# A change to a kernel

A Trainium2 kernel in raw Bass. Each change is traced through the code before it is run; then its result is given, and at the end why.

## The inputs

From the reference program:

~~~python
kernel_name = 'mk_conv_preact_d2_conv_nchw384_r4_25cd39'
_drawn_inputs = setup_inputs
def setup_inputs(seed: int=0):
    np.random.seed(seed)
    _w = jnp.asarray
    def _rec_inputs():
        import jax
        import jax.numpy as jnp
        _gk = jax.random.key(seed)
        x = -0.0002221 + 1 * jax.random.normal(jax.random.fold_in(_gk, 1), (16, 96, 16, 16), jnp.float32)
        return x
    x = _rec_inputs()
    def _L0_conv_setup():
        import jax, jax.numpy as jnp
        import numpy as np
        from jax import lax
        NUM_HEADS = 8
        EPS = 1e-12
        def _l2norm(t):
            n = jnp.sqrt(jnp.sum(t * t, axis=-1, keepdims=True))
            return t / jnp.maximum(n, EPS)
        key = jax.random.key(seed)
        k1, k2, k3, k4 = jax.random.split(key, 4)
        b, c, h, w = (16, 96, 16, 16)
        x = jax.random.normal(k1, (b, c, h, w), dtype=jnp.float32)
        w_qkv = jax.random.normal(k2, (3 * c, c), dtype=jnp.float32) * (1.0 / np.sqrt(c))
        w_dw = jax.random.normal(k3, (3 * c, 1, 3, 3), dtype=jnp.float32) * (1.0 / 3.0)
        w_proj = jax.random.normal(k4, (c, c), dtype=jnp.float32) * (1.0 / np.sqrt(c))
        temperature = jnp.ones((1, NUM_HEADS, 1, 1), dtype=jnp.float32)
        return {'x': x, 'w_qkv': w_qkv, 'w_dw': w_dw, 'w_proj': w_proj, 'temperature': temperature}
    _L0_conv_all = _L0_conv_setup()
    _L0_conv_in = {k: v for k, v in _L0_conv_all.items() if k in ('w_qkv', 'w_dw', 'w_proj', 'temperature')}
    del _L0_conv_all
    def _L1_conv_setup():
        import jax, jax.numpy as jnp
        import numpy as np
        B, C, H, W = (32, 96, 28, 28)
        E, HID, K = (4, 96, 2)
        key = jax.random.key(seed)
        ks = jax.random.split(key, 5)
        x = jax.random.normal(ks[0], (B, C, H, W), jnp.float32)
        gate_w = jax.random.normal(ks[1], (C, E), jnp.float32) * 0.02
        gate_b = jnp.zeros((E,), jnp.float32)
        w1 = jax.random.normal(ks[2], (E, HID, C), jnp.float32) * 0.02
        b1 = jnp.zeros((E, HID), jnp.float32)
        w2 = jax.random.normal(ks[3], (E, C, HID), jnp.float32) * 0.02
        b2 = jnp.zeros((E, C), jnp.float32)
        return {'x': x, 'gate_w': gate_w, 'gate_b': gate_b, 'w1': w1, 'b1': b1, 'w2': w2, 'b2': b2}
    _L1_conv_all = _L1_conv_setup()
    _L1_conv_in = {k: v for k, v in _L1_conv_all.items() if k in ('gate_w', 'gate_b', 'w1', 'b1', 'w2', 'b2')}
    del _L1_conv_all
    return {'x': x, 'L0_conv_w_qkv': _L0_conv_in['w_qkv'], 'L0_conv_w_dw': _L0_conv_in['w_dw'], 'L0_conv_w_proj': _L0_conv_in['w_proj'], 'L0_conv_temperature': _L0_conv_in['temperature'], 'L1_conv_gate_w': _L1_conv_in['gate_w'], 'L1_conv_gate_b': _L1_conv_in['gate_b'], 'L1_conv_w1': _L1_conv_in['w1'], 'L1_conv_b1': _L1_conv_in['b1'], 'L1_conv_w2': _L1_conv_in['w2'], 'L1_conv_b2': _L1_conv_in['b2']}
def setup_inputs(seed=0):
    import zlib
    import numpy as np
    out = dict(_drawn_inputs(seed))
    spreads = {'L0_conv_temperature': (1.0, 0.6),
     'L1_conv_gate_b': (0.0, 0.8),
     'L1_conv_b1': (0.0, 0.335),
     'L1_conv_b2': (0.0, 0.1)}
    factors = {'L1_conv_gate_w': 8.0}
    for name, (base, spread) in spreads.items():
        noise = np.random.default_rng([zlib.crc32(name.encode()), seed]).standard_normal(out[name].shape)
        drawn = base * np.exp(spread * noise) if base else spread * noise
        out[name] = jnp.asarray(drawn.astype(out[name].dtype))
    for name, factor in factors.items():
        out[name] = (out[name] * factor).astype(out[name].dtype)
    return out
~~~

## The kernel

This version passes the check below. Parts that the changes do not touch are left out, as marked.

~~~python
from contextlib import ExitStack
import concourse.bass as bass
from concourse import mybir
ALU = mybir.AluOpType
ACT = mybir.ActivationFunctionType
AX = mybir.AxisListType
F32 = mybir.dt.float32
F16 = mybir.dt.float16
BF16 = mybir.dt.bfloat16
B, C, H, W = 16, 96, 16, 16
HW = H * W
PAIRS = B // 2
T = 2 * HW
TILES = T // 128
TAPS = 9
# ... lines 16 to 18 left out
EXPERTS = 4
ED = EXPERTS * C
MT = ED // 128
QK = 2 * C
GN_EPS = 1e-5
L2_EPS = 1e-12
# ... lines 25 to 31 stand in the diff
VROWS = 2 * H + 1
PLAIN = 3
PACKS = 6
CONSTS = [("ident", 128), ("avg", C), ("dev", C), ("head", C), ("slot", D), ("tri", 16),
          ("sel", 2), ("part", 3)]
# ... lines 37 to 42 left out
def build(nc, x, w_qkv, w_dw, w_proj, temperature, gate_w, gate_b, w1, b1, w2, b2, consts, out):
    ctx = ExitStack()
    with ctx:
        def sb(name, shape, dt=F32):
            return ctx.enter_context(nc.sbuf_tensor(name, shape, dt))
        def sem(name):
            return ctx.enter_context(nc.semaphore(name))
        cst = sb("cst", [128, CONST_W])
        def const(name, parts):
            a, b = CONST_AT[name]
            return cst[0:parts, a:b]
# ... lines 54 to 66 left out
        ones = sb("ones", [128, 128])
        minus_half = sb("minus_half", [C, 4])
# ... lines 69 to 89 left out
        w2T = sb("w2T", [128, MT, C])
# ... lines 91 to 111 left out
        norm2 = sb("norm2", [C, 4])
        rnorm = sb("rnorm", [C, 4])
# ... lines 114 to 125 left out
        xn2 = [sb(f"xn2_{p}", [C, T]) for p in range(2)]
        xn2_hi = [sb(f"xn2_hi{p}", [C, T], F16) for p in range(2)]
        xn2_lo = [sb(f"xn2_lo{p}", [C, T], F16) for p in range(2)]
# ... lines 129 to 134 stand in the diff
        g_sum = sb("g_sum", [128, NT])
        g_rec = sb("g_rec", [128, NT])
# ... lines 137 to 146 stand in the diff
        top_exp = sb("top_exp", [128, NT])
        top_den = sb("top_den", [128, NT])
        top_w = sb("top_w", [128, 2, NT])
        tw_hi = sb("tw_hi", [128, 2, NT], BF16)
        tw_rest = sb("tw_rest", [128, 2, NT])
        tw_mid = sb("tw_mid", [128, 2, NT], BF16)
        tw_lo = sb("tw_lo", [128, 2, NT], BF16)
        u_tok = sb("u_tok", [128, NT, U], BF16)
        ident_bf = sb("ident_bf", [128, 128], BF16)
        u_sb = sb("u_sb", [U, B * HW], BF16)
        on_rows = sb("on_rows", [U, 2 * EXPERTS])
        on_cols = sb("on_cols", [EXPERTS, U])
        spread0 = sb("spread0", [U, EXPERTS, C])
        spread = sb("spread", [U, ED], BF16)
        bias_hi = sb("bias_hi", [U, C], BF16)
# ... lines 162 to 169 stand in the diff
        bank = [ctx.enter_context(nc.psum_tensor(f"bank{n}", [128, 512], F32)) for n in range(8)]
        qk_ps = bank[0:2]
        v_ps = bank[2]
        sc_ps = bank[3]
        small_ps = bank[4]
# ... lines 175 to 180 stand in the diff
        in_dw = sem("in_dw")
        in_late = sem("in_late")
        in_x = [sem(f"in_x{i}") for i in range(3)]
# ... lines 184 to 217 left out
        v_taken = sem("v_taken")
# ... lines 219 to 221 left out
        qk_taken = sem("qk_taken")
        gram_done = sem("gram_done")
        gram_taken = sem("gram_taken")
        norm2_ready = sem("norm2_ready")
        rnorm_ready = sem("rnorm_ready")
# ... lines 227 to 229 left out
        rk_taken = sem("rk_taken")
# ... lines 231 to 236 left out
        x1_done = sem("x1_done")
# ... lines 238 to 240 left out
        xn2_lo_ready = sem("xn2_lo_ready")
        gate_done = sem("gate_done")
        logit_free = sem("logit_free")
# ... lines 244 to 249 stand in the diff
        count_done = sem("count_done")
        on_cols_ready = sem("on_cols_ready")
        bias_done = sem("bias_done")
        spread_ready = sem("spread_ready")
        bias_ready = sem("bias_ready")
        u_ready = sem("u_ready")
        uT_done = sem("uT_done")
        u_taken = sem("u_taken")
        coef_done = sem("coef_done")
        mixed_done = sem("mixed_done")
        y_done = sem("y_done")
# ... lines 261 to 264 left out
        def wait(eng, s, value):
            if not isinstance(value, int) or value > 0:
                eng.wait_ge(s, value)
        def wait_apart(eng, s, value):
# ... lines 269 to 274 stand in the diff
            return t[0:C, dx, :, 1:H + 1, :]
        def window(t, half, dy):
            r = 8 * half + dy
# ... lines 278 to 289 left out
        def v_window(dy, dx):
            at = (1 + dy) * VP + 1 + dx
# ... lines 292 to 345 left out
        def _(eng):
# ... lines 347 to 360 left out
            def take_v(i):
# ... lines 362 to 367 left out
                eng.copy(grid, v_ps[0:C, :].rearrange("c (b h w) -> c b h w", b=2, w=W)).then_inc(v_taken, 1)
            def centre_tap(i, par):
                eng.wait_ge(v_taken, i + 1)
# ... lines 371 to 375 left out
            def take_qk(i, b):
                eng.wait_ge(tile_done, TILES * i + 2 * b + 2)
                wait(eng, gram_done, i)
                src = qk_ps[b][:, 0:2 * QK].rearrange("p (t o) -> p t o", t=2)
                eng.copy(qk_sb[:, 2 * b:2 * b + 2, :], src)
                eng.activation(qk_sq[:, 2 * b:2 * b + 2, :], src, ACT.Square).then_inc(qk_taken, 1)
            def relu(m, lo, hi):
                for n in range(lo, hi):
# ... lines 384 to 389 stand in the diff
                eng.activation(dev2[:, :], small_ps[0:C, DEVI:DEVI + 4], ACT.Square).then_inc(dev_ready, 1)
# ... lines 391 to 396 stand in the diff
                    for b in range(2):
                        a = eng.activation(xs[q][:, b * HW:(b + 1) * HW], x_sb[:, i + 1, b * HW:(b + 1) * HW],
# ... lines 399 to 405 left out
                    eng.copy(inner(x_a[q], 1), src).then_inc(hi_mid, 1)
# ... lines 407 to 409 left out
                    eng.copy(inner(x_a[q], 2)[:, :, :, 0:W - 1], src[:, :, :, 1:W]).then_inc(hi_ready, 1)
                if att:
                    eng.wait_ge(sc_ready, i)
                    eng.activation(sc_exp[:, :, :], sc_in[:, :, :], ACT.Exp).then_inc(exp_ready, 1)
# ... lines 414 to 425 left out
                if moe:
                    eng.wait_ge(norm_done, i + 2)
                    wait(eng, hid_free, MT * (i - 4) + MT + 3)
# ... lines 429 to 434 left out
                if moe:
                    xn2_half(1).then_inc(xn2_ready, 1)
                    eng.wait_ge(xn2_ready, i - 1)
                    eng.copy(xn2_hi[par][:, :], xn2[par][:, :]).then_inc(xn2_hi_ready, 1)
                if conv:
# ... lines 440 to 457 stand in the diff
            eng.memset(minus_half[:, :], -0.5).then_inc(ones_set, 1)
            eng.memset(x_sb[:, PAIRS, :], 0.0).then_inc(ones_set, 1)
# ... lines 460 to 468 left out
            eng.memset(ones[:, :], 1.0).then_inc(ones_set, 1)
            def low_parts(i, q):
                wait_apart(eng, hi_mid, i + 2)
# ... lines 472 to 488 stand in the diff
                    wait_apart(eng, xn2_hi_ready, i - 1)
# ... lines 490 to 495 stand in the diff
                eng.wait_ge(prep, 5)
                for s in range(3):
                    to = sc_ps[0:C, s * C:(s + 1) * C] if s < 2 else v_ps[0:C, 0:C]
                    mm = eng.transpose(to, wqkv_scaled[:, s, :], const("ident", C)[:, 0:C])
                mm.then_inc(wT_ready, 1)
            def prepare_late():
                eng.wait_ge(w1_step, 4)
                eng.transpose(out_ps[0:C, 0:C], wproj_sb[:, :], const("ident", C)[:, 0:C])
                for m in range(MT):
                    eng.transpose(hid_ps[1][0:C, m * 128:(m + 1) * 128], w1_scaled[:, m, :], const("ident", 128))
                    mm = eng.transpose(hid_ps[2][:, m * C:(m + 1) * C], w2_sb[:, m * 128:(m + 1) * 128],
                                       const("ident", C)[:, 0:C])
                mm.then_inc(late_T, 1)
            def conv_taps(i, par, n, first, last):
                b, half = n // 2, n % 2
                if half == 0 and first == 0:
                    wait(eng, qk_taken, 2 * i + b - 1)
                ps = qk_ps[b][:, half * QK:(half + 1) * QK]
                if isinstance(i, int) and i == 0 and n < PLAIN:
                    if n == 0 and first == 0:
                        eng.wait_ge(lo_ready, 1)
                    for t in range(first, last):
# ... lines 518 to 524 left out
                        mm = eng.matmul(ps, lo, w_a[0:C, t, :], start=False, stop=(t == TAPS - 1),
                                        skip_group_check=True)
                else:
# ... lines 528 to 532 left out
                    for t in range(first, last):
# ... lines 534 to 536 left out
                        mm = eng.matmul(ps, window(x_b[par][:, dx, b], half, dy), w_b[:, t, :], start=False,
                                        stop=False, skip_group_check=True)
                        if dx == 2:
                            mm = eng.matmul(ps, window(x_c[par][:, b], half, dy), w_c[:, dy, :], start=False,
# ... lines 541 to 573 left out
            def norms(i):
# ... lines 575 to 577 left out
                for b in range(2):
                    for kind in range(2):
                        at = SQ + 2 * kind + b
                        mm = eng.matmul(sc_ps[0:C, at:at + 1], sq_sum[:, b, kind * C:(kind + 1) * C],
# ... lines 582 to 587 left out
            def mix_heads(i):
# ... lines 589 to 592 left out
                for b in range(2):
                    mm = eng.matmul(small_ps[0:C, MIX + b * C:MIX + (b + 1) * C], attn[:, b, :], wprojT[:, :],
                                    start=True, stop=True)
                mm.then_inc(mix_done, 1)
            def apply_mix(i, par):
# ... lines 598 to 600 left out
                for b in range(2):
                    mm = eng.matmul(out_ps[0:C, b * HW:(b + 1) * HW], mix_sb[:, b, :],
# ... lines 603 to 605 left out
            def gate(i, par, att):
# ... lines 607 to 611 left out
                for t in range(TILES):
                    mm = eng.matmul(small_ps[:, LOGIT + 4 * t:LOGIT + 4 * t + 4], xn2[par][:, t * 128:(t + 1) * 128],
                                    gate_w_sb[:, :], start=True, stop=True)
                mm.then_inc(gate_done, 1)
            def first(m, par, lo, hi, v_count):
                for n in range(lo, hi):
                    eng.wait_ge(hid_free, MT * m + n + 1)
                    if n == 0:
                        if isinstance(m, int) and m == 0:
                            eng.wait_ge(w1_step, 5)
                        wait(eng, v_taken, v_count)
                        eng.wait_ge(xn2_lo_ready, m + 1)
                    ps = hid_ps[n][:, :]
                    eng.matmul(ps, w1_hi[:, n, :], xn2_hi[par][:, :], start=True, stop=False)
                    eng.matmul(ps, w1_lo[:, n, :], xn2_hi[par][:, :], start=False, stop=False)
                    eng.matmul(ps, w1_hi[:, n, :], xn2_lo[par][:, :], start=False, stop=True).then_inc(hid_done, 1)
            def turn(i, par, nxt, conv, att, moe, hid):
# ... lines 629 to 637 left out
                if att:
                    norms(i)
                norm_vars(i)
                if conv:
# ... lines 642 to 649 stand in the diff
                if isinstance(i, int) and i == -1:
# ... lines 651 to 688 stand in the diff
                    eng.matmul(bank[m][:, :], spread[:, m * 128:(m + 1) * 128], u_sb[:, bass.ts(i, T)],
                               start=True, stop=True).then_inc(coef_done, 1)
# ... lines 691 to 710 stand in the diff
                coefs(2 * k + 2)
                second(2 * k + 1, 1)
            coefs(PAIRS - 1)
            second(PAIRS - 2, 0)
            second(PAIRS - 1, 1)
        @block.vector
        def _(eng):
            eng.sem_inc(logit_free, 1)
# ... lines 719 to 758 left out
            def prep_w1():
# ... lines 760 to 767 left out
                eng.reciprocal(w1_scale[:, :], w1_row_max[:, :]).then_inc(w1_step, 1)
# ... lines 769 to 772 left out
            def prep_late():
# ... lines 774 to 777 left out
                eng.tensor_tensor(floors[:, :, :], floors[:, :, :], floors[:, :, :], ALU.mult).then_inc(floors_set, 1)
                eng.tensor_tensor(temp_own[:, :], temp_all[:, :],
                                  const("head", C).rearrange("p (h e) -> p h e", e=D)[:, :, 0], ALU.mult)\
                   .then_inc(temp_ready, 1)
                eng.wait_ge(temp_ready, 1)
# ... lines 783 to 788 stand in the diff
                s.then_inc(x_stats_done, 1)
            def x1_stats(j):
                wait_apart(eng, x1_done, j + 1)
# ... lines 792 to 794 left out
            def channel_means(i, nxt, moe):
                if nxt:
                    wait_apart(eng, x_stats_done, i + 2)
                if moe:
                    wait_apart(eng, x1_stats_done, i - 1)
# ... lines 800 to 805 stand in the diff
                if att:
                    taps(a, q, 6, 7)
                eng.wait_ge(mv_ready, i + 2)
                eng.wait_ge(dev_ready, i + 2)
                eng.tensor_tensor(var_dev[:, :], mv[:, :, 1], dev2[:, :], ALU.add).then_inc(vd_ready, 1)
                if att:
                    taps(a, q, 7, 8)
                if isinstance(i, int) and i == 1:
                    prep_late()
                    eng.wait_ge(late_set, 1)
                    eng.tensor_tensor(w1_lo[:, :, :], hid_ps[1][0:C, 0:ED].rearrange("p (m d) -> p m d", m=MT),
                                      w1_hi[:, :, :], ALU.subtract).then_inc(w1_step, 1)
                if att:
                    eng.wait_ge(gram_done, i)
                    eng.tensor_tensor(norm2[:, :], sc_ps[0:C, SQ:SQ + 4], floors[:, :, :].rearrange("p k b -> p (k b)"),
                                      ALU.max).then_inc(norm2_ready, 1)
                    eng.tensor_tensor(masked[:, :, :], sc_ps[0:C, 0:2 * C].rearrange("p (b e) -> p b e", b=2),
                                      const("head", C).unsqueeze(1).broadcast_to([C, 2, C]), ALU.mult)\
                       .then_inc(sm_step, 1)
                    eng.wait_ge(sm_step, SM * a + 1)
                    eng.tensor_reduce(picked[:, :, :], masked[:, :, :].rearrange("p b (h e) -> p b e h", h=HEADS),
                                      AX.X, ALU.add).then_inc(sm_step, 1)
# ... lines 828 to 833 stand in the diff
                    taps(i, par, 0, 1)
                eng.wait_ge(rstd_ready, i + 2)
                eng.scalar_tensor_tensor(out=shift[:, :], in0=small_ps[0:C, MEAN:MEAN + 4], scalar=-1.0,
# ... lines 837 to 842 stand in the diff
                    eng.wait_ge(rnorm_ready, i)
                    eng.tensor_tensor(k_diag[:, :, :], const("slot", C).unsqueeze(1).broadcast_to([C, 2, D]),
                                      rnorm[:, 2:4].unsqueeze(2).broadcast_to([C, 2, D]), ALU.mult)\
                       .then_inc(diag_ready, 1)
                    eng.tensor_scalar(q_fac[:, :], rnorm[:, 0:2], temp_sb[:, 0:1], None, ALU.mult)\
# ... lines 848 to 850 left out
                if att:
                    eng.wait_ge(rk_done, i)
                    eng.wait_ge(sm_step, SM * a + 3)
                    eng.tensor_tensor(sc_k[:, :, :], picked[:, :, :],
                                      sc_ps[0:C, RK:RK + 2 * D].rearrange("p (b e) -> p b e", b=2), ALU.mult)\
                       .then_inc(rk_taken, 1)
                    eng.wait_ge(rk_taken, i)
                    eng.tensor_tensor(sc_qk[:, :, :], sc_k[:, :, :], q_fac[:, :].unsqueeze(2).broadcast_to([C, 2, D]),
                                      ALU.mult).then_inc(sm_step, 1)
# ... lines 860 to 869 left out
                if isinstance(i, int) and i == 1:
                    eng.wait_ge(in_rest, 16 * (PAIRS - 3))
# ... lines 872 to 874 left out
                if att:
                    eng.wait_ge(exp_ready, i)
                    eng.tensor_reduce(sc_sum[:, :], sc_exp[:, :, :], AX.X, ALU.add).then_inc(sm_step, 1)
                    eng.wait_ge(sm_step, SM * a + 6)
                    eng.reciprocal(sc_rec[:, :], sc_sum[:, :]).then_inc(sm_step, 1)
                    eng.wait_ge(sm_step, SM * a + 7)
                    eng.tensor_tensor(probs[:, :, :], sc_exp[:, :, :], sc_rec[:, :].unsqueeze(2).broadcast_to([C, 2, D]),
                                      ALU.mult).then_inc(sm_step, 1)
                    eng.wait_ge(sm_step, SM * a + 8)
                    wait(eng, mix_done, i - 1)
                    for b in range(2):
                        s = eng.tensor_tensor(attn[:, b, :].rearrange("p (h e) -> p h e", h=HEADS),
# ... lines 887 to 892 stand in the diff
                    prep_w1()
                if conv:
                    taps(i, par, 5, 6)
                if att:
                    eng.wait_ge(out_done, i)
                    eng.tensor_tensor(x_sb[:, a, :], x_sb[:, a, :], out_ps[0:C, :], ALU.add).then_inc(x1_done, 1)
                    x1_stats(a)
                if moe:
                    eng.wait_ge(gate_done, i - 1)
                    eng.scalar_tensor_tensor(
                        out=logits[:, m, :, :],
                        in0=small_ps[:, LOGIT:LOGIT + 4 * TILES].rearrange("p (t e) -> p t e", t=TILES),
                        scalar=1.0 / X_SCALE, in1=gate_b_sb[:, :].unsqueeze(1).broadcast_to([128, TILES, EXPERTS]),
# ... lines 906 to 911 stand in the diff
                if lo == 0:
                    eng.wait_ge(v_init, i + 1)
                for n in range(lo, hi):
# ... lines 915 to 917 left out
                    eng.scalar_tensor_tensor(out=v_acc[par][:, :, :], in0=v_window(dy, dx), scalar=v_taps[:, t:t + 1],
                                             in1=v_acc[par][:, :, :], op0=ALU.mult, op1=ALU.add).then_inc(tap_done, 1)
            eng.wait_ge(in_x[0], 16)
            x_stats(0)
# ... lines 922 to 1000 stand in the diff
                    eng.wait_ge(coef_done, MT * i + m + 1)
                    eng.tensor_tensor(h_mixed[par][:, m, :], hidden[:, i, m, :], bank[m][:, :], ALU.mult)\
                       .then_inc(mixed_done, 1)
            def add(i, par):
                eng.wait_ge(y_done, i + 1)
# ... lines 1006 to 1013 stand in the diff
            with eng.Fori(1, PAIRS // 2 - 1) as k:
                mix(2 * k + 1, 1)
                add(2 * k, 0)
                mix(2 * k + 2, 0)
                add(2 * k + 1, 1)
# ... lines 1019 to 1054 left out
~~~

## The check

Each version is built for the chip and then run in the instruction-level simulator with its race detector on. The run must end, and the outputs must be finite and agree with the reference within bounds. A version can fail by a data race, a semaphore race, a deadlock, NaN or inf, wrong values, a read of memory that it has not written, or a refusal by the build. The simulator fills memory that was never written with NaN and refuses most reads of bytes that still belong to an earlier tile. The race detector takes semaphore waits and drains, with what follows from them, as order. Queue order serves between TensorE's matmuls and transposes, except in the row-tile case below; on another engine it does not order a compute instruction's write after an earlier compute instruction's read, whatever the distance. It also counts as data races, when nothing orders them, two engines on one PSUM bank and 32-partition quadrant, reads included; two matmuls from different row tiles of one tiling mode into one bank and quadrant; and two Pool instructions in which different Q7 cores both read or both write the same 16 partitions, the cores being counted from each operand's start partition. A wait on an engine's compute instruction covers its earlier compute instructions. Most reads of SBUF or PSUM bytes last written under another tensor's name are refused, padding included.

## Change 1, to the kernel above

~~~diff
--- before.py
+++ after.py
@@ -25,7 +25,6 @@
 X_SCALE = 16.0
 W_SCALE = 16.0
 TINY = 1e-20
-TOP_DIFF = 14
 URANK = 6
 U = 2 * URANK
 VP = W + 1
@@ -129,6 +128,7 @@
         hidden = sb("hidden", [128, PAIRS, MT, T])
         logits = sb("logits", [128, PAIRS, TILES, EXPERTS])
         NT = PAIRS * TILES
+        EARLY = (PAIRS - 2) * TILES
         g_max = sb("g_max", [128, NT])
         g_in = sb("g_in", [128, NT, EXPERTS])
         g_exp = sb("g_exp", [128, NT, EXPERTS])
@@ -137,10 +137,11 @@
         g_prob = sb("g_prob", [128, NT, EXPERTS])
         beats = sb("beats", [128, NT, EXPERTS, EXPERTS])
         ties = sb("ties", [128, NT, 16])
+        tied = sb("tied", [128, NT, 16])
         beaten = sb("beaten", [128, NT, 16])
         rank = sb("rank", [128, NT, EXPERTS])
         chosen = sb("chosen", [128, 2, NT, EXPERTS])
-        present = sb("present", [128, 2, EXPERTS])
+        present = sb("present", [128, 3, 2, EXPERTS])
         top_all = sb("top_all", [128, 2, NT, EXPERTS])
         top = sb("top", [128, 2, NT])
         top_diff = sb("top_diff", [128, NT])
@@ -162,8 +163,11 @@
         bias_rest = sb("bias_rest", [U, C])
         bias_mid = sb("bias_mid", [U, C], BF16)
         bias_lo = sb("bias_lo", [U, C], BF16)
+        bias32 = sb("bias32", [U, C])
         bias_a = sb("bias_a", [U, C])
         bias_b = sb("bias_b", [U, C])
+        bias_c = sb("bias_c", [U, C])
+        bias_d = sb("bias_d", [U, C])
         bias_u = sb("bias_u", [U, C], BF16)
         h_mixed = [sb(f"h_mixed{p}", [128, MT, T]) for p in range(2)]
         out_sb = [sb(f"out_sb{p}", [C, T]) for p in range(2)]
@@ -175,6 +179,7 @@
         out_ps = bank[5]
         hid_ps = [bank[2], bank[6], bank[7]]
         y_ps = bank[6:8]
+        uT_bank = [sc_ps, out_ps, sc_ps, sc_ps]
         MEAN, DEVI, VAR, MIX, LOGIT = 0, 4, 8, 16, 16 + QK
         SQ, RK = QK, QK + 4
         in_w = sem("in_w")
@@ -244,6 +249,10 @@
         hid_done = sem("hid_done")
         hid_free = sem("hid_free")
         g_step = sem("g_step")
+        g_in_ready = sem("g_in_ready")
+        top_diff_ready = sem("top_diff_ready")
+        bias_copied = sem("bias_copied")
+        bias_step = sem("bias_step")
         g_exp_ready = sem("g_exp_ready")
         top_exp_ready = sem("top_exp_ready")
         present_ready = sem("present_ready")
@@ -269,6 +278,12 @@
             wait(eng, s, value)
             if not isinstance(value, int):
                 eng.sem_inc(passed, 1)
+        def i_is(i, value):
+            return isinstance(i, int) and i == value
+        def last_heads(i):
+            return i_is(i, PAIRS)
+        def chunk(c):
+            return slice(0, EARLY) if c == 0 else slice(EARLY, NT)
         def pair_packed(pair, parity):
             return 8 * PACKS * (pair - parity) + 16 * PACKS
         def inner(t, dx):
@@ -384,6 +399,12 @@
                     eng.wait_ge(hid_done, MT * m + n + 1)
                     eng.activation(hidden[:, m, n, :], hid_ps[n][:, :], ACT.Relu,
                                    bias=b1_sb[:, n:n + 1], scale=w1_back[:, n:n + 1]).then_inc(hid_free, 1)
+            def gate_exps(c):
+                eng.wait_ge(g_in_ready, c + 1)
+                eng.activation(g_exp[:, chunk(c), :], g_in[:, chunk(c), :], ACT.Exp).then_inc(g_exp_ready, 1)
+            def top_exps(c):
+                eng.wait_ge(top_diff_ready, c + 1)
+                eng.activation(top_exp[:, chunk(c)], top_diff[:, chunk(c)], ACT.Exp).then_inc(top_exp_ready, 1)
             def turn(i, par, nxt, conv, att, moe, hid):
                 q = 1 - par
                 eng.wait_ge(mean_ready, i + 2)
@@ -391,6 +412,9 @@
                 if conv:
                     take_v(i)
                     centre_tap(i, par)
+                if last_heads(i):
+                    relu(i - 3, 0, MT)
+                    gate_exps(0)
                 if nxt:
                     eng.wait_ge(norm_done, i + 2)
                     wait(eng, lo_mid, i)
@@ -440,18 +464,24 @@
                     take_qk(i, 1)
                 if isinstance(i, int) and i == 0:
                     copy_late()
-                if hid:
+                if i_is(i, PAIRS + 1):
+                    top_exps(0)
+                if hid and not last_heads(i):
                     relu(i - 3, 0, MT)
             turns(eng, turn)
-            eng.wait_ge(g_step, 2)
-            eng.activation(g_exp[:, :, :], g_in[:, :, :], ACT.Exp).then_inc(g_exp_ready, 1)
-            relu(PAIRS - 1, 0, MT)
-            eng.wait_ge(g_step, TOP_DIFF)
-            eng.activation(top_exp[:, :], top_diff[:, :], ACT.Exp).then_inc(top_exp_ready, 1)
-            for n in range(4):
+            def take_u(n):
                 eng.wait_ge(uT_done, n + 1)
                 eng.copy(u_sb[:, n * 1024:(n + 1) * 1024],
-                         bank[n][0:U, :].bitcast(BF16)[:, 0:1024]).then_inc(u_taken, 1)
+                         uT_bank[n][0:U, :].bitcast(BF16)[:, 0:1024]).then_inc(u_taken, 1)
+            gate_exps(1)
+            take_u(0)
+            take_u(1)
+            relu(PAIRS - 1, 0, MT)
+            eng.wait_ge(bias_done, 1)
+            eng.copy(bias32[:, :], out_ps[0:U, 0:C]).then_inc(bias_copied, 1)
+            take_u(2)
+            top_exps(1)
+            take_u(3)
         @block.gpsimd
         def _(eng):
             eng.memset(mv[:, :, :], 1.0)
@@ -472,17 +502,21 @@
                 wait_apart(eng, tile_done, 4 * i)
                 eng.tensor_tensor(inner(x_lo[q], 1), xs[q][:, :].rearrange("c (b h w) -> c b h w", b=2, w=W),
                                   inner(x_a[q], 1), ALU.subtract).then_inc(lo_mid, 1)
+            def head_rnorm(i):
+                eng.wait_ge(norm2_ready, i)
+                eng.tensor_tensor(rnorm[:, :], norm2[:, :], minus_half[:, :], ALU.pow).then_inc(rnorm_ready, 1)
             def turn(i, par, nxt, conv, att, moe, hid):
                 q = 1 - par
                 if att:
                     sq = qk_sq[:, :, :].rearrange("p (b h) o -> p b h o", b=2)
                     wait_apart(eng, qk_taken, 2 * i)
                     eng.tensor_tensor(sq_sum[:, :, :], sq[:, :, 0, :], sq[:, :, 1, :], ALU.add).then_inc(sq_ready, 1)
+                if last_heads(i):
+                    head_rnorm(i)
                 eng.wait_ge(eps_ready, i + 2)
                 eng.tensor_tensor(rstd[:, :], var_eps[:, :], minus_half[:, :], ALU.pow).then_inc(rstd_ready, 1)
-                if att:
-                    eng.wait_ge(norm2_ready, i)
-                    eng.tensor_tensor(rnorm[:, :], norm2[:, :], minus_half[:, :], ALU.pow).then_inc(rnorm_ready, 1)
+                if att and not last_heads(i):
+                    head_rnorm(i)
                 if nxt:
                     low_parts(i, q)
                 if moe:
@@ -490,6 +524,23 @@
                     eng.tensor_tensor(xn2_lo[par][:, :], xn2[par][:, :], xn2_hi[par][:, :], ALU.subtract)\
                        .then_inc(xn2_lo_ready, 1)
             turns(eng, turn)
+            steps = [0]
+            def step(ins):
+                steps[0] += 1
+                ins.then_inc(bias_step, 1)
+                eng.wait_ge(bias_step, steps[0])
+            def part(k):
+                return const("part", U)[:, k:k + 1].broadcast_to([U, C])
+            eng.wait_ge(bias_copied, 1)
+            step(eng.tensor_copy(bias_hi[:, :], bias32[:, :]))
+            step(eng.tensor_tensor(bias_rest[:, :], bias32[:, :], bias_hi[:, :], ALU.subtract))
+            step(eng.tensor_copy(bias_mid[:, :], bias_rest[:, :]))
+            step(eng.tensor_tensor(bias_lo[:, :], bias_rest[:, :], bias_mid[:, :], ALU.subtract))
+            eng.tensor_tensor(bias_a[:, :], bias_hi[:, :], part(0), ALU.mult)
+            eng.tensor_tensor(bias_b[:, :], bias_mid[:, :], part(1), ALU.mult)
+            step(eng.tensor_tensor(bias_c[:, :], bias_lo[:, :], part(2), ALU.mult))
+            step(eng.tensor_tensor(bias_d[:, :], bias_a[:, :], bias_b[:, :], ALU.add))
+            eng.tensor_tensor(bias_u[:, :], bias_d[:, :], bias_c[:, :], ALU.add).then_inc(bias_ready, 1)
         @block.tensor
         def _(eng):
             def prepare_qkv():
@@ -642,8 +693,12 @@
                     conv_taps(i, par, 0, 3, TAPS)
                     conv_taps(i, par, 1, 0, TAPS)
                     conv_taps(i, par, 2, 0, 3)
+                if last_heads(i):
+                    first(i - 3, 1 - par, 0, 2, PAIRS)
                 if att:
                     spread_rk(i)
+                if last_heads(i):
+                    first(i - 3, 1 - par, 2, MT, 0)
                 if conv:
                     conv_taps(i, par, 2, 3, TAPS)
                     conv_taps(i, par, 3, 0, TAPS)
@@ -651,38 +706,41 @@
                     prepare_qkv()
                 if isinstance(i, int) and i == 0:
                     prepare_late()
-                if hid:
+                if hid and not last_heads(i):
                     first(i - 3, 1 - par, 0, 2, i + 1 if conv else PAIRS)
                 if att:
                     mix_heads(i)
-                if hid:
+                if hid and not last_heads(i):
                     first(i - 3, 1 - par, 2, MT, 0)
                 if att:
                     apply_mix(i, par)
                 if moe:
                     gate(i, par, att)
             turns(eng, turn)
-            first(PAIRS - 1, 1, 0, MT, PAIRS)
+            def turn_u(n):
+                for s in range(8):
+                    mm = eng.transpose(uT_bank[n][0:U, :].bitcast(BF16)[:, s * 128:(s + 1) * 128],
+                                       u_tok[:, 8 * n + s, :], ident_bf[:, :])
+                mm.then_inc(uT_done, 1)
+            eng.wait_ge(u_ready, 1)
+            eng.wait_ge(rk_taken, PAIRS)
+            eng.wait_ge(x1_done, PAIRS)
+            turn_u(0)
+            turn_u(1)
+            first(PAIRS - 1, 1, 0, 2, PAIRS)
             eng.wait_ge(present_ready, 1)
             eng.wait_ge(logit_free, PAIRS + 1)
-            eng.matmul(small_ps[0:U, 0:2 * EXPERTS], ones[:, 0:U], present[:, :, :].rearrange("p r e -> p (r e)"),
+            both = present[:, 2, :, :]
+            eng.matmul(small_ps[0:U, 0:2 * EXPERTS], ones[:, 0:U], both.rearrange("p r e -> p (r e)"),
                        start=True, stop=True)
             for r in range(2):
-                mm = eng.matmul(small_ps[0:EXPERTS, 16 + r * URANK:16 + (r + 1) * URANK], present[:, r, :],
+                mm = eng.matmul(small_ps[0:EXPERTS, 16 + r * URANK:16 + (r + 1) * URANK], both[:, r, :],
                                 ones[:, 0:URANK], start=True, stop=True)
             mm.then_inc(count_done, 1)
+            first(PAIRS - 1, 1, 2, MT, 0)
             eng.wait_ge(on_cols_ready, 1)
-            eng.wait_ge(x1_done, PAIRS)
+            eng.wait_ge(u_taken, 2)
             eng.matmul(out_ps[0:U, 0:C], on_cols[:, :], b2_sb[:, :], start=True, stop=True).then_inc(bias_done, 1)
-            eng.wait_ge(u_ready, 1)
-            eng.wait_ge(rk_taken, PAIRS)
-            eng.wait_ge(qk_taken, 2 * PAIRS)
-            eng.wait_ge(v_taken, PAIRS)
-            for n in range(4):
-                for s in range(8):
-                    mm = eng.transpose(bank[n][0:U, :].bitcast(BF16)[:, s * 128:(s + 1) * 128],
-                                       u_tok[:, 8 * n + s, :], ident_bf[:, :])
-                mm.then_inc(uT_done, 1)
             def coefs(i):
                 for m in range(MT):
                     wait_apart(eng, mixed_done, MT * i + m - MT + 1)
@@ -691,20 +749,25 @@
             def second(i, par):
                 wait_apart(eng, y_taken, i - 1)
                 ps = y_ps[par][0:C, :]
-                eng.matmul(ps, bias_u[:, :], u_sb[:, bass.ts(i, T)], start=True, stop=False)
                 for m in range(MT):
                     eng.wait_ge(mixed_done, MT * i + m + 1)
-                    mm = eng.matmul(ps, w2T[:, m, :], h_mixed[par][:, m, :], start=False, stop=(m == MT - 1))
-                mm.then_inc(y_done, 1)
+                    eng.matmul(ps, w2T[:, m, :], h_mixed[par][:, m, :], start=(m == 0), stop=False)
+                if i_is(i, 0):
+                    eng.wait_ge(bias_ready, 1)
+                eng.matmul(ps, bias_u[:, :], u_sb[:, bass.ts(i, T)], start=False, stop=True).then_inc(y_done, 1)
             eng.wait_ge(spread_ready, 1)
-            eng.wait_ge(u_taken, 4)
+            eng.wait_ge(qk_taken, 2 * PAIRS)
+            eng.wait_ge(hid_free, MT * PAIRS + 3)
             coefs(0)
-            eng.wait_ge(bias_ready, 1)
-            eng.wait_ge(hid_free, MT * PAIRS + 3)
+            turn_u(2)
             coefs(1)
             second(0, 0)
+            eng.wait_ge(u_taken, 3)
             coefs(2)
             second(1, 1)
+            eng.wait_ge(u_ready, 2)
+            turn_u(3)
+            eng.wait_ge(u_taken, 4)
             with eng.Fori(1, PAIRS // 2 - 1) as k:
                 coefs(2 * k + 1)
                 second(2 * k, 0)
@@ -783,6 +846,7 @@
                 eng.tensor_reduce(temp_sb[:, :], temp_own[:, :], AX.X, ALU.add).then_inc(temp_ready, 1)
                 eng.wait_ge(temp_ready, 2)
                 eng.wait_ge(floors_set, 2)
+                eng.tensor_copy(ident_bf[:, :], const("ident", 128))
             def x_stats(j):
                 for b in range(2):
                     s = eng.bn_stats(stats[:, b, :], x_sb[:, j, b * HW:(b + 1) * HW])
@@ -800,6 +864,70 @@
                 for b in ((0, 1) if nxt else ()) + ((2, 3) if moe else ()):
                     s = eng.bn_aggr(mv[:, b, :], stats[:, b, :])
                 s.then_inc(mv_ready, 1)
+            steps = [0]
+            def step(ins):
+                steps[0] += 1
+                ins.then_inc(g_step, 1)
+                eng.wait_ge(g_step, steps[0])
+            def gate_logits(c):
+                t = chunk(c)
+                flat = logits[:, :, :, :].rearrange("p i t e -> p (i t) e")[:, t, :]
+                eng.wait_ge(logit_free, PAIRS - 1 if c == 0 else PAIRS + 1)
+                step(eng.tensor_reduce(g_max[:, t], flat, AX.X, ALU.max))
+                eng.tensor_tensor(g_in[:, t, :], flat, g_max[:, t].unsqueeze(2).broadcast_to(list(flat.shape)),
+                                  ALU.subtract).then_inc(g_in_ready, 1)
+            def gate_compare(c):
+                t = chunk(c)
+                n = t.stop - t.start
+                every = [128, n, EXPERTS, EXPERTS]
+                score_j = g_exp[:, t, :].unsqueeze(2).broadcast_to(every)
+                score_e = g_exp[:, t, :].unsqueeze(3).broadcast_to(every)
+                eng.wait_ge(g_exp_ready, c + 1)
+                eng.tensor_tensor(beats[:, t, :, :], score_j, score_e, ALU.is_gt)
+                step(eng.tensor_tensor(ties[:, t, :].rearrange("p t (e j) -> p t e j", e=EXPERTS), score_j, score_e,
+                                       ALU.is_equal))
+                step(eng.tensor_tensor(tied[:, t, :], ties[:, t, :],
+                                       const("tri", 128).unsqueeze(1).broadcast_to([128, n, 16]), ALU.mult))
+                step(eng.tensor_tensor(beaten[:, t, :], tied[:, t, :],
+                                       beats[:, t, :, :].rearrange("p t e j -> p t (e j)"), ALU.add))
+            def gate_present(c):
+                t = chunk(c)
+                step(eng.tensor_reduce(rank[:, t, :], beaten[:, t, :].rearrange("p t (e j) -> p t e j", e=EXPERTS),
+                                       AX.X, ALU.add))
+                eng.tensor_scalar(chosen[:, 0, t, :], rank[:, t, :], 0.0, None, ALU.is_equal)
+                step(eng.tensor_scalar(chosen[:, 1, t, :], rank[:, t, :], 1.0, None, ALU.is_equal))
+                step(eng.tensor_reduce(present[:, c, :, :], chosen[:, :, t, :].rearrange("p r t e -> p r e t"),
+                                       AX.X, ALU.max))
+                if c == 1:
+                    eng.tensor_tensor(present[:, 2, :, :], present[:, 0, :, :], present[:, 1, :, :], ALU.max)\
+                       .then_inc(present_ready, 1)
+            def gate_scores(c):
+                t = chunk(c)
+                n = t.stop - t.start
+                step(eng.tensor_reduce(g_sum[:, t], g_exp[:, t, :], AX.X, ALU.add))
+                step(eng.reciprocal(g_rec[:, t], g_sum[:, t]))
+                step(eng.tensor_tensor(g_prob[:, t, :], g_exp[:, t, :],
+                                       g_rec[:, t].unsqueeze(2).broadcast_to([128, n, EXPERTS]), ALU.mult))
+                step(eng.tensor_tensor(top_all[:, :, t, :], chosen[:, :, t, :],
+                                       g_prob[:, t, :].unsqueeze(1).broadcast_to([128, 2, n, EXPERTS]), ALU.mult))
+                step(eng.tensor_reduce(top[:, :, t], top_all[:, :, t, :], AX.X, ALU.add))
+                eng.tensor_tensor(top_diff[:, t], top[:, 1, t], top[:, 0, t], ALU.subtract).then_inc(top_diff_ready, 1)
+            def gate_weights(c):
+                t = chunk(c)
+                n = t.stop - t.start
+                eng.wait_ge(top_exp_ready, c + 1)
+                step(eng.tensor_scalar(top_den[:, t], top_exp[:, t], 1.0, None, ALU.add))
+                step(eng.reciprocal(top_w[:, 0, t], top_den[:, t]))
+                step(eng.tensor_tensor(top_w[:, 1, t], top_exp[:, t], top_w[:, 0, t], ALU.mult))
+                step(eng.tensor_copy(tw_hi[:, :, t], top_w[:, :, t]))
+                step(eng.tensor_tensor(tw_rest[:, :, t], top_w[:, :, t], tw_hi[:, :, t], ALU.subtract))
+                step(eng.tensor_copy(tw_mid[:, :, t], tw_rest[:, :, t]))
+                step(eng.tensor_tensor(tw_lo[:, :, t], tw_rest[:, :, t], tw_mid[:, :, t], ALU.subtract))
+                for part, at, k in ((tw_hi, 0, 3), (tw_mid, 3, 2), (tw_lo, 5, 1)):
+                    s = eng.tensor_copy(
+                        u_tok[:, t, :].rearrange("p t (r u) -> p r t u", r=2)[:, :, :, at:at + k],
+                        part[:, :, t].unsqueeze(3).broadcast_to([128, 2, n, k]))
+                s.then_inc(u_ready, 1)
             def turn(i, par, nxt, conv, att, moe, hid):
                 q = 1 - par
                 a, m = i - 1, i - 2
@@ -828,6 +956,10 @@
                 eng.wait_ge(var_ready, i + 2)
                 eng.tensor_scalar(var_eps[:, :], small_ps[0:C, VAR:VAR + 4], GN_EPS, X_SCALE ** -2, ALU.add, ALU.mult)\
                    .then_inc(eps_ready, 1)
+                if last_heads(i):
+                    gate_logits(0)
+                if i_is(i, PAIRS + 1):
+                    gate_scores(0)
                 if isinstance(i, int) and i == -1:
                     prep_scales()
                 if conv:
@@ -837,6 +969,8 @@
                                          in1=rstd[:, :], op0=ALU.mult, op1=ALU.mult).then_inc(norm_done, 1)
                 if isinstance(i, int) and i == -1:
                     scale_weights()
+                if i_is(i, PAIRS + 1):
+                    gate_weights(0)
                 if conv:
                     taps(i, par, 1, 2)
                 if att:
@@ -887,6 +1021,8 @@
                                               probs[:, b, :].unsqueeze(1).broadcast_to([C, HEADS, D]),
                                               const("head", C).rearrange("p (h e) -> p h e", h=HEADS), ALU.mult)
                     s.then_inc(attn_ready, 1)
+                if last_heads(i):
+                    gate_compare(0)
                 if conv:
                     taps(i, par, 3, 5)
                 if isinstance(i, int) and i == 0:
@@ -906,6 +1042,8 @@
                         op0=ALU.mult, op1=ALU.add).then_inc(logit_free, 1)
                 if ahead or att:
                     channel_means(i + 1, ahead, att)
+                if last_heads(i):
+                    gate_present(0)
             SM = 8
             OUTER = [(dy, dx) for dy in (-1, 0, 1) for dx in (-1, 0, 1) if (dy, dx) != (0, 0)]
             def taps(i, par, lo, hi):
@@ -922,79 +1060,19 @@
             eng.wait_ge(ones_set, 1)
             channel_means(-1, True, False)
             turns(eng, turn)
-            steps = [0]
-            def step(ins):
-                steps[0] += 1
-                ins.then_inc(g_step, 1)
-                eng.wait_ge(g_step, steps[0])
-            flat = logits[:, :, :, :].rearrange("p i t e -> p (i t) e")
-            eng.wait_ge(logit_free, PAIRS + 1)
-            step(eng.tensor_reduce(g_max[:, :], flat, AX.X, ALU.max))
-            step(eng.tensor_tensor(g_in[:, :, :], flat, g_max[:, :].unsqueeze(2).broadcast_to([128, NT, EXPERTS]),
-                                   ALU.subtract))
-            eng.wait_ge(g_exp_ready, 1)
-            step(eng.tensor_reduce(g_sum[:, :], g_exp[:, :, :], AX.X, ALU.add))
-            step(eng.reciprocal(g_rec[:, :], g_sum[:, :]))
-            step(eng.tensor_tensor(g_prob[:, :, :], g_exp[:, :, :],
-                                   g_rec[:, :].unsqueeze(2).broadcast_to([128, NT, EXPERTS]), ALU.mult))
-            every = [128, NT, EXPERTS, EXPERTS]
-            score_j = g_prob[:, :, :].unsqueeze(2).broadcast_to(every)
-            score_e = g_prob[:, :, :].unsqueeze(3).broadcast_to(every)
-            step(eng.tensor_tensor(beats[:, :, :, :], score_j, score_e, ALU.is_gt))
-            step(eng.tensor_tensor(ties[:, :, :].rearrange("p t (e j) -> p t e j", e=EXPERTS), score_j, score_e,
-                                   ALU.is_equal))
-            step(eng.tensor_tensor(beaten[:, :, :], ties[:, :, :],
-                                   const("tri", 128).unsqueeze(1).broadcast_to([128, NT, 16]), ALU.mult))
-            step(eng.tensor_tensor(beaten[:, :, :], beaten[:, :, :],
-                                   beats[:, :, :, :].rearrange("p t e j -> p t (e j)"), ALU.add))
-            step(eng.tensor_reduce(rank[:, :, :], beaten[:, :, :].rearrange("p t (e j) -> p t e j", e=EXPERTS),
-                                   AX.X, ALU.add))
-            eng.tensor_scalar(chosen[:, 0, :, :], rank[:, :, :], 0.0, None, ALU.is_equal)
-            step(eng.tensor_scalar(chosen[:, 1, :, :], rank[:, :, :], 1.0, None, ALU.is_equal))
-            eng.tensor_reduce(present[:, :, :], chosen[:, :, :, :].rearrange("p r t e -> p r e t"), AX.X, ALU.max)\
-               .then_inc(present_ready, 1)
-            step(eng.tensor_tensor(top_all[:, :, :, :].rearrange("p r t e -> p r (t e)"),
-                                   chosen[:, :, :, :].rearrange("p r t e -> p r (t e)"),
-                                   g_prob[:, :, :].rearrange("p t e -> p (t e)").unsqueeze(1)
-                                   .broadcast_to([128, 2, NT * EXPERTS]), ALU.mult))
-            step(eng.tensor_reduce(top[:, :, :], top_all[:, :, :, :], AX.X, ALU.add))
-            step(eng.tensor_tensor(top_diff[:, :], top[:, 1, :], top[:, 0, :], ALU.subtract))
-            assert steps[0] == TOP_DIFF
-            eng.wait_ge(top_exp_ready, 1)
-            step(eng.tensor_scalar(top_den[:, :], top_exp[:, :], 1.0, None, ALU.add))
-            step(eng.reciprocal(top_w[:, 0, :], top_den[:, :]))
-            step(eng.tensor_tensor(top_w[:, 1, :], top_exp[:, :], top_w[:, 0, :], ALU.mult))
-            eng.tensor_copy(ident_bf[:, :], const("ident", 128))
-            step(eng.tensor_copy(tw_hi[:, :, :], top_w[:, :, :]))
-            step(eng.tensor_tensor(tw_rest[:, :, :], top_w[:, :, :], tw_hi[:, :, :], ALU.subtract))
-            step(eng.tensor_copy(tw_mid[:, :, :], tw_rest[:, :, :]))
-            step(eng.tensor_tensor(tw_lo[:, :, :], tw_rest[:, :, :], tw_mid[:, :, :], ALU.subtract))
-            for part, at, n in ((tw_hi, 0, 3), (tw_mid, 3, 2), (tw_lo, 5, 1)):
-                s = eng.tensor_copy(
-                    u_tok[:, :, :].rearrange("p t (r u) -> p r t u", r=2)[:, :, :, at:at + n],
-                    part[:, :, :].unsqueeze(3).broadcast_to([128, 2, NT, n]))
-            s.then_inc(u_ready, 1)
+            gate_logits(1)
+            gate_compare(1)
+            gate_present(1)
             eng.wait_ge(count_done, 1)
+            step(eng.tensor_scalar(on_rows[:, :], small_ps[0:U, 0:2 * EXPERTS], 1.0, None, ALU.min))
             eng.tensor_scalar(on_cols[:, :], small_ps[0:EXPERTS, 16:16 + U], 1.0, None, ALU.min)\
                .then_inc(on_cols_ready, 1)
-            step(eng.tensor_scalar(on_rows[:, :], small_ps[0:U, 0:2 * EXPERTS], 1.0, None, ALU.min))
             step(eng.tensor_scalar(spread0[:, :, :], on_rows[:, 0:EXPERTS].unsqueeze(2).broadcast_to([U, EXPERTS, C]),
                                    const("sel", U)[:, 0:1], None, ALU.mult))
             eng.scalar_tensor_tensor(out=spread[:, :].rearrange("p (e d) -> p e d", e=EXPERTS),
                                      in0=on_rows[:, EXPERTS:2 * EXPERTS].unsqueeze(2).broadcast_to([U, EXPERTS, C]),
                                      scalar=const("sel", U)[:, 1:2], in1=spread0[:, :, :],
                                      op0=ALU.mult, op1=ALU.add).then_inc(spread_ready, 1)
-            eng.wait_ge(bias_done, 1)
-            step(eng.tensor_copy(bias_hi[:, :], out_ps[0:U, 0:C]))
-            step(eng.tensor_tensor(bias_rest[:, :], out_ps[0:U, 0:C], bias_hi[:, :], ALU.subtract))
-            step(eng.tensor_copy(bias_mid[:, :], bias_rest[:, :]))
-            step(eng.tensor_tensor(bias_lo[:, :], bias_rest[:, :], bias_mid[:, :], ALU.subtract))
-            step(eng.tensor_scalar(bias_a[:, :], bias_hi[:, :], const("part", U)[:, 0:1], None, ALU.mult))
-            step(eng.scalar_tensor_tensor(out=bias_b[:, :], in0=bias_mid[:, :], scalar=const("part", U)[:, 1:2],
-                                          in1=bias_a[:, :], op0=ALU.mult, op1=ALU.add))
-            eng.scalar_tensor_tensor(out=bias_u[:, :], in0=bias_lo[:, :], scalar=const("part", U)[:, 2:3],
-                                     in1=bias_b[:, :], op0=ALU.mult, op1=ALU.add).then_inc(bias_ready, 1)
-            eng.wait_ge(hid_free, MT * PAIRS + 3)
             def mix(i, par):
                 wait(eng, y_done, i - 1)
                 for m in range(MT):
@@ -1006,8 +1084,11 @@
                 wait(eng, stored[par], 8 * (i - par))
                 eng.tensor_tensor(out_sb[par][:, :], x_sb[:, i, :], y_ps[par][0:C, :], ALU.add)\
                    .then_inc(y_taken, 1)
+            eng.wait_ge(hid_free, MT * PAIRS + 3)
             mix(0, 0)
+            gate_scores(1)
             mix(1, 1)
+            gate_weights(1)
             add(0, 0)
             mix(2, 0)
             add(1, 1)
~~~

### Trace

1. The diff, hunk by hunk.
   - `TOP_DIFF` goes. `EARLY = (PAIRS - 2) * TILES` = 24 arrives, with NT = 32.
   - New `tied`. `present` grows to [128, 3, 2, 4]. New `bias32`, `bias_c`, `bias_d`.
   - `uT_bank = [sc_ps, out_ps, sc_ps, sc_ps]`, that is banks 3, 5, 3, 3 in place of 0 to 3.
   - Four new semaphores, and the helpers `i_is`, `last_heads` (i = 8) and `chunk` (tiles 0..23, 24..31).
   - Scalar: `relu(5)` and `gate_exps(0)` move to the head of turn 8, `top_exps(0)` goes into turn 9, and the tail is new.
   - Pool: `head_rnorm` goes ahead of rstd in turn 8, and the bias split moves here.
   - Tensor: `first(5)` goes around `spread_rk`; `turn_u` is split; the bias matmul comes last in `second`; waits are rearranged.
   - Vector: `ident_bf` moves into `prep_late`; the gate chain is cut into two chunks spread over turns 8, 9 and the tail.

2. Space and names. `tied` adds 2048 bytes a partition, `present` 64, and the three [U, C] F32 tensors 384 each: 3264 bytes. The total cannot be formed from the printed lines, and the growth is small. The four semaphores stay below the 256 on the core that the Trainium skill's overview gives, of which some are reserved, as far as the printed list shows. `turns` is left out; turns 8 and 9 lack `conv`, and the code's own tests need an int there.

3. Do the chunk-0 logits exist at turn 8? `logit_free` begins at 1 and gains one per pair in turn m+2. After turn 7 the pairs 0..5 give 7, and `gate_logits(0)` waits for `PAIRS - 1` = 7. Tiles 0..23 are exactly pairs 0..5. Chunk 1 waits for 9, which is all eight pairs. The wait values close this.

4. Can turn 8 deadlock? Scalar does dev2, then `relu(5)`, which needs hid_done 16..18.
   - Tensor `first(5, 0..1)` needs hid_free 16 and 17. The final value 27 = 3*8+3 shows a start of 3, so relu(4) leaves 18. It also needs v_taken 8 (turn 7) and xn2_lo_ready 6 (turn 7). All are there.
   - `first(5, 2)` stands behind `spread_rk(8)`, which consumes k_diag from Vector. Its own wait lines are left out. Vector reaches k_diag after gram_done, norm2, var_ready, var_eps, `gate_logits(0)` and rstd_ready.
   - Does any of these need Scalar past `relu(5)`? dev_ready is raised before the relu, and the last qk_taken comes from turn 7. Neither needs it.
   - Pool now waits norm2_ready before eps_ready. Vector writes norm2 before var_eps, so that order agrees.
   - Scalar then meets `g_in_ready` 1, raised before k_diag, and after it the softmax Exp. `gate_compare(0)` comes after attn on Vector and needs only that earlier gate Exp. No cycle among the printed lines.

5. Does early `head_rnorm(8)` overwrite rnorm under a reader? Turn 7's k_diag and q_fac are Vector instructions before the turn 8 norm2. A wait on norm2_ready 8 covers them. Closed. The early `first(5)` writes bank 2, guarded by `wait(eng, v_taken, v_count)` with 8; the call with `v_count` 0 covers only n = 2 and skips that branch.

6. Turn 9. Vector: var_eps, `gate_scores(0)` raising top_diff_ready 1, shift, norm_done, then `gate_weights(0)` waiting top_exp_ready 1. Scalar needs norm_done 11 before its xn2 work, which Vector raises before that wait; then hid_free 21 = 3+18, reached by relu(5). After it `top_exps(0)` finds top_diff_ready 1. Closed.

7. Are the Vector dependencies within the chain ordered? The Trainium skill's Vector page warns that the DRAIN does not make a same-engine read after write safe, so each needs a wait.
   - g_max is stepped before g_in. beats has no increment, but the ties step follows it and covers it; tied and beaten are stepped.
   - rank is stepped. chosen 0 is covered by the step on chosen 1. Each `present[:, c]` is stepped before the max.
   - g_sum, g_rec, g_prob, top_all and top are stepped, as are top_den, both top_w rows and all the splits.
   - The three u_tok copies write disjoint columns, and the last one's increment covers the others.
   - Chunks use disjoint tile columns, so nothing is overwritten. The new operands have at most three free dimensions, for instance `chosen[:, :, t, :]` as [2, 24, 4]. Closed by the `step` calls.

8. Values. Ranking g_exp in place of g_prob keeps order, since each token's row is multiplied by one positive g_rec; only roundings into a tie could differ, which is rare. The combined `present` is the max of both chunks, as one reduce gave. `ident_bf` is written in `prep_late` at turn 1, before Vector's u_ready.

9. Who holds banks 3 and 5 when `turn_u` writes?
   - The last printed Vector read of sc_ps is sc_k, raising rk_taken; Tensor waits 8. The last out_ps read is x1_done; Tensor waits 8.
   - `turn_u(0)` and `turn_u(1)` read tiles 0..15, and `turn_u(2)` 16..23, all from u_ready 1. `turn_u(3)` reads 24..31 after u_ready 2.
   - The bias matmul into out_ps follows u_taken 2. `turn_u(2)` reuses bank 3 after that same wait. `turn_u(3)` follows u_taken 3. No Tensor write meets a Scalar read there.

10. Can the tail deadlock? Each queue in turn.
   - Scalar: gate_exps(1), take_u 0 and 1, relu(7), bias copy, take_u(2), top_exps(1), take_u(3).
   - Tensor: turn_u 0 and 1, `first(7, 0..1)`, counts after present_ready, `first(7, 2)`, bias after on_cols_ready and u_taken 2, `coefs(0)`, turn_u(2), `coefs(1)`, `second(0)`.
   - Vector: logits, compare and present for chunk 1, count_done, on_rows, on_cols, spread, hid_free 27, mix(0), scores(1), mix(1), weights(1).
   - relu(7) needs all of `first(7)`, which needs present_ready, which needs gate_exps(1), first on Scalar. hid_free 27 follows.
   - coefs(1) needs mixed_done 1..3 from mix(0). `second(0)` needs bias_ready, from Pool after the Scalar copy. u_taken 3 needs turn_u(2), already issued. coefs(2) needs mixed_done 4..6 from mix(1), which needs coef_done 4..6. u_ready 2 needs top_exps(1), which stands behind take_u(2) and needs top_diff_ready 2, raised before mix(1). Everything moves.

11. Do the coefs banks and u_sb columns hold? Banks 0 and 1 are free by qk_taken 16, bank 2 by hid_free 27. coefs 0..3 read u_sb columns 0..2047, covered by u_taken 2. coefs 4 and up run in or after the Fori, after u_taken 4. take_u(2) and take_u(3) write columns 2048 and up, disjoint from the concurrent reads.

12. The accumulation in `second`. The first w2T matmul has `start=(m == 0)` and the bias matmul `start=False, stop=True`, so the PSUM page's rule holds: the first clears, the rest add. y_done moves to the last matmul. Later pairs need no bias_ready wait, since Tensor passed it at i = 0.

13. Pool bias work. Is PSUM touched? No: it reads `bias32`, copied by Scalar from out_ps, which the skill's ban on GpSimd reading PSUM requires. Operands are SBUF, start at partition 0, and `part(k)` repeats one column. hi, rest, mid and lo are each stepped. The step on bias_c covers bias_a and bias_b; bias_d is stepped before bias_u. The arithmetic is hi*p0 + mid*p1 + lo*p2, as before.

14. Weighing. No fault was found. The riskiest new access is `turn_u(2)` into sc_ps, where Scalar read take_u(0); `eng.wait_ge(u_taken, 2)` before the bias matmul closes it. The remaining doubt lies in left-out waits of `spread_rk` and `turns`, and in the unseen space total. The forecast is a pass.

Verdict before the run: it passes the check (chance of passing: 86 in 100).

### Result

The version passed the check.

## Why change 1 passed

A near version failed with a data race:

~~~text
PsumBankConflict: PSUM bank conflict (core 0): PE WRITE(bank1) and the earlier Activation READ(bank1) both use PSUM bank 1, partitions 0-31, and nothing orders them: the earlier instruction is Activation instruction #191 and engine PE is only synchronized with Activation instructions through #189.
Prior Instruction I-600 : ACT TensorCopy wait:S[uT_done]>=2 out=[dt.bfloat16@u_sb_set+1024:[[4096, 12], [1, 1024]]] in=[dt.bfloat16@bank1_set:[[1024, 12], [1, 1024]]]  update:S[u_taken]++1
[cut]
~~~

From that version to this one:

~~~diff
--- before.py
+++ after.py
@@ -180,5 +180,5 @@
         hid_ps = [bank[2], bank[6], bank[7]]
         y_ps = bank[6:8]
-        uT_bank = [bank[0], bank[1], bank[3], bank[3]]
+        uT_bank = [sc_ps, out_ps, sc_ps, sc_ps]
         MEAN, DEVI, VAR, MIX, LOGIT = 0, 4, 8, 16, 16 + QK
         SQ, RK = QK, QK + 4
@@ -476,8 +476,8 @@
             gate_exps(1)
             take_u(0)
+            take_u(1)
             relu(PAIRS - 1, 0, MT)
             eng.wait_ge(bias_done, 1)
             eng.copy(bias32[:, :], out_ps[0:U, 0:C]).then_inc(bias_copied, 1)
-            take_u(1)
             take_u(2)
             top_exps(1)
@@ -725,7 +725,7 @@
             eng.wait_ge(u_ready, 1)
             eng.wait_ge(rk_taken, PAIRS)
-            eng.wait_ge(qk_taken, 2 * PAIRS)
-            for n in range(3):
-                turn_u(n)
+            eng.wait_ge(x1_done, PAIRS)
+            turn_u(0)
+            turn_u(1)
             first(PAIRS - 1, 1, 0, 2, PAIRS)
             eng.wait_ge(present_ready, 1)
@@ -740,5 +740,5 @@
             first(PAIRS - 1, 1, 2, MT, 0)
             eng.wait_ge(on_cols_ready, 1)
-            eng.wait_ge(x1_done, PAIRS)
+            eng.wait_ge(u_taken, 2)
             eng.matmul(out_ps[0:U, 0:C], on_cols[:, :], b2_sb[:, :], start=True, stop=True).then_inc(bias_done, 1)
             def coefs(i):
@@ -757,8 +757,8 @@
                 eng.matmul(ps, bias_u[:, :], u_sb[:, bass.ts(i, T)], start=False, stop=True).then_inc(y_done, 1)
             eng.wait_ge(spread_ready, 1)
-            eng.wait_ge(u_taken, 1)
+            eng.wait_ge(qk_taken, 2 * PAIRS)
             eng.wait_ge(hid_free, MT * PAIRS + 3)
             coefs(0)
-            eng.wait_ge(u_taken, 2)
+            turn_u(2)
             coefs(1)
             second(0, 0)
~~~

The riskiest place is the PSUM banks that the transposed tokens shared with `coefs` in the near version. `coefs(0)` writes `bank[m]`, banks 0 to 2. In the near version `uT_bank` began `[bank[0], bank[1], ...`, `take_u(1)` stood after the bias copy, and just before `coefs(0)` the only waits on Scalar's tail were `eng.wait_ge(u_taken, 1)` and the `hid_free` wait. Those order Tensor behind `take_u(0)` and the relus, not behind `take_u(1)`. The message shows that read: I-600, `wait:S[uT_done]>=2`, reading bank1, #191, with PE synchronized only through #189. The PE write is likely the m = 1 matmul of `coefs(0)`; the message does not name it.

Now `uT_bank = [sc_ps, out_ps, sc_ps, sc_ps]` keeps the transposes off banks 0 to 2, and `eng.wait_ge(qk_taken, 2 * PAIRS)` with `hid_free` 27 frees those for `coefs(0)`. Banks 3 and 5 are reused only after `eng.wait_ge(u_taken, 2)`, and bank 3 again after `u_taken` 3. `take_u(1)` moved ahead of the bias copy, so the bias matmul's wait cannot close a cycle.

The deciding rule is in the check's text and the PSUM page: two engines on one bank and quadrant need an order, reads included.

The trace in hindsight. Steps 9 and 11 decided it: step 9 gives bank 3 and 5 reuse behind `u_taken`, step 11 frees banks 0 and 1 by `qk_taken` 16 and bank 2 by `hid_free` 27. Recounted, 2*8 = 16, 3*8+3 = 27 and the 3264 bytes of step 2 hold. Step 10's queue walk also explains why `take_u(1)` stands before the bias copy. Steps 2, 4 and 14 rested on left-out lines: `turns`, the waits of `spread_rk` and the space total. The pass settles those for the simulator; a chip run is not run.

To carry over. When a tail is reordered so that PSUM banks are written while another engine still copies from them, check for each bank's next writer that its wait covers the last reader, for instance by that reader's increment or a later compute instruction's on that engine, not only an earlier one on that engine.
